# A change to a kernel

A Trainium2 kernel in raw Bass. Each change is traced through the code before it is run; then its result is given, and at the end why.

## The inputs

The reference program's inputs, by name, type and shape:

~~~text
x: float32 [50000, 128]
src: int32 [25000]
dst: int32 [25000]
edge_attr3_4x1: float32 [25000, 4, 1]
edge_attr_70: float32 [25000, 70]
L0_gnn_Wf: float32 [449, 128]
L0_gnn_bf: float32 [128]
L0_gnn_Wq: float32 [128, 128]
L0_gnn_Wk: float32 [128, 128]
L0_gnn_Wa: float32 [128, 1]
L0_gnn_Wu: float32 [128, 128]
L0_gnn_bu: float32 [128]
~~~

## The kernel

This version passes the check below. Parts that the changes do not touch are left out, as marked.

~~~python
from contextlib import ExitStack
import concourse.bass as bass
from concourse import mybir
F32 = mybir.dt.float32
F16 = mybir.dt.float16
I32 = mybir.dt.int32
ALU = mybir.AluOpType
ACT = mybir.ActivationFunctionType
N = 50000
E = 25000
D = 128
H = 4
HF = D // H
EF = 65
Q = 4
ST = Q * 128
NS = -(-E // ST)
NT = NS * Q
NP = NT * 128
HALF = NT // 2
TAIL = E - (NT - 1) * 128
ZP, ZR = 96, 11
ROWS = NS * ZP * ZR
ZK = 7
NZ = NS // ZK
assert NZ * ZK == NS
assert ROWS >= N + ST
AW = D + 4
XW = D + 1
EPS = 1e-5
C = 392
M = 128 * C
XROW = M
ZROW = M + 128
UR = ZROW + 8
B = 8
NB = C // B
CH = C // 2
SN = 512
SHIFT = 15
BIAS = 256
EP, EC = 125, 200
PAD_CODE = (N + BIAS) << SHIFT
PAD = 2.0 ** ((PAD_CODE >> 23) - 127) * (1 + (PAD_CODE & 0x7FFFFF) / 2.0 ** 23)
HI = 98
HG = 4
NHG = 2 * EC // HG
HR = 8
CODES = 25
R = 6
NCH = (N // 128) // R
NMAIN = NCH * R * 128
NREST = N - NMAIN
FLIPS = {k: 2 if k == 9 else 1 for k in range(1, 17)}
EARLY = [(k, j) for k in range(1, 10) for j in range(k - 1, -1, -1)]
PER_STEP = 9
TURN0 = len(EARLY) // PER_STEP
TURNS = 14
HIST0 = TURN0 + TURNS - 1
GROUPS = 4
HISTN = NHG // GROUPS
NSUM = 10
AHEAD = 9
def sort_before(k):
    return 1 + sum(FLIPS[i] + 2 * i + (2 if i >= 10 else 0) for i in range(1, k))
def sort_at(k):
    return k * (k - 1) // 2 % 2
# ... lines 68 to 73 left out
def build(nc, x, src, dst, e_in, ea_in, Wf, bf, Wq, Wk, Wa, Wu, bu, out):
    key_rows = nc.dram_tensor("key_rows", (NP,), I32).ap()
    agg = nc.dram_tensor("agg", (ROWS, AW), F32).ap()
    x1 = nc.dram_tensor("x1", (N, XW), F32).ap()
    edge_d = nc.dram_tensor("edge_d", (E, 8), F32).ap()
    sorted_d = nc.dram_tensor("sorted_d", (128 * SN,), F32).ap()
    row_of = nc.dram_tensor("row_of", (HI * 512,), I32).ap()
    u = [nc.dram_tensor(f"u{i}", (UR, D), F32).ap() for i in range(3)]
    total = [nc.dram_tensor(f"total{i}", (UR, D), F32).ap() for i in range(3)]
    with ExitStack() as ctx:
        def sb(name, shape, dt=F32, stage=None):
            return (stage or ctx).enter_context(nc.sbuf_tensor(name, shape, dt))
        def sem(name):
            return ctx.enter_context(nc.semaphore(name))
        psum = ctx.enter_context(nc.psum_tensor("psum", [128, 4096], F32))
# ... lines 89 to 92 left out
        after = sb("after", [128, 128])
# ... lines 94 to 99 left out
        before = sb("before", [128, Q, ST])
# ... lines 101 to 105 left out
        cont = sb("cont", [128, C])
        in_first = sb("in_first", [128, C])
        is_end = sb("is_end", [128, C])
        first_idx = sb("first_idx", [128, 1], I32)
        chain = sb("chain", [128, 128])
# ... lines 111 to 117 left out
        held = ctx.enter_context(ExitStack())
# ... lines 119 to 136 left out
        sign_lo = [sb(f"sign_lo{i}", [EP, HG, 512], F16, held) for i in range(HR)]
        four = [t[0:HI, :, :].rearrange("p g l -> p (g l)") for t in sign_lo]
        span_f, span_q, span_r = (four[i].bitcast(F32).rearrange("p (t l) -> p t l", t=2) for i in range(3))
        span_i = four[3].bitcast(I32).rearrange("p (t l) -> p t l", t=2)
        balance, cnt, cum = (four[4 + i][:, 0:1024].bitcast(F32) for i in range(3))
        row_i = four[7][:, 0:1024].bitcast(I32)
        base_sb = sb("base_sb", [HI, 1], F32, held)
# ... lines 144 to 176 left out
        hi_set, lo_set, counted, cnt_set, base_done, row_set, row_out = (sem(n) for n in (
            "hi_set", "lo_set", "counted", "cnt_set", "base_done", "row_set", "row_out"))
# ... lines 179 to 192 left out
        DECODE = HIST0 + 5
        PREFIX = HIST0 + 1 + HISTN
        with nc.Block() as block:
# ... lines 196 to 440 left out
            def _(v):
# ... lines 442 to 568 left out
                def spans():
                    v.wait_ge(base_done, 1)
                    v.tensor_copy(base_sb[:, :], side[0:HI, 0:1]).then_inc(cnt_set, 1)
                    v.wait_ge(cnt_set, 5)
                    v.tensor_scalar(span_f[:, 0, :], cum[:, :], base_sb[:, 0:1], -1.0, ALU.add, ALU.add
                                    ).then_inc(cnt_set, 1)
                    v.wait_ge(cnt_set, 6)
                    v.scalar_tensor_tensor(span_f[:, 1, :], span_f[:, 0, :], 1.0, cnt[:, :], ALU.add, ALU.subtract
                                           ).then_inc(cnt_set, 1)
                    v.wait_ge(cnt_set, 7)
                    v.tensor_scalar(span_i[:, :, :], span_f[:, :, :], 1.0 / C, None, ALU.mult).then_inc(cnt_set, 1)
                    v.wait_ge(cnt_set, 8)
                    v.tensor_copy(span_q[:, :, :], span_i[:, :, :]).then_inc(cnt_set, 1)
                    v.wait_ge(cnt_set, 9)
                    v.scalar_tensor_tensor(span_r[:, :, :], span_q[:, :, :], -float(C), span_f[:, :, :], ALU.mult, ALU.add
                                           ).then_inc(cnt_set, 1)
                    v.wait_ge(cnt_set, 10)
                    v.scalar_tensor_tensor(span_q[:, :, :], span_r[:, :, :], float(C), span_q[:, :, :], ALU.is_ge, ALU.add
                                           ).then_inc(cnt_set, 1)
                    v.tensor_scalar(span_r[:, :, :], span_r[:, :, :], 0.0, None, ALU.is_lt).then_inc(cnt_set, 1)
                    v.wait_ge(cnt_set, 12)
                    v.tensor_tensor(span_q[:, :, :], span_q[:, :, :], span_r[:, :, :], ALU.subtract).then_inc(cnt_set, 1)
                def rows_of_nodes():
                    v.wait_ge(cnt_set, 13)
                    v.tensor_tensor(span_r[:, 0, :], span_q[:, 0, :], span_q[:, 1, :], ALU.not_equal).then_inc(cnt_set, 1)
                    v.scalar_tensor_tensor(span_r[:, 1, :], span_q[:, 0, :], float(XROW), span_f[:, 0, :],
                                           ALU.add, ALU.subtract).then_inc(cnt_set, 1)
                    v.wait_ge(cnt_set, 15)
                    v.tensor_tensor(span_r[:, 1, :], span_r[:, 1, :], span_r[:, 0, :], ALU.mult).then_inc(cnt_set, 1)
                    v.wait_ge(cnt_set, 16)
                    v.tensor_tensor(span_f[:, 0, :], span_f[:, 0, :], span_r[:, 1, :], ALU.add).then_inc(cnt_set, 1)
                    v.tensor_scalar(span_r[:, 0, :], cnt[:, :], 0.0, None, ALU.is_equal).then_inc(cnt_set, 1)
                    v.wait_ge(cnt_set, 18)
                    v.tensor_scalar(span_r[:, 1, :], span_f[:, 0, :], -1.0, float(ZROW), ALU.mult, ALU.add
                                    ).then_inc(cnt_set, 1)
                    v.wait_ge(cnt_set, 19)
                    v.tensor_tensor(span_r[:, 1, :], span_r[:, 1, :], span_r[:, 0, :], ALU.mult).then_inc(cnt_set, 1)
                    v.wait_ge(cnt_set, 20)
                    v.tensor_tensor(row_i[:, :], span_f[:, 0, :], span_r[:, 1, :], ALU.add).then_inc(row_set, 1)
# ... lines 608 to 627 left out
                def chains():
                    v.wait_ge(key0_done, 1)
                    v.scalar_tensor_tensor(chain[:, :], side[:, 128:256], keyf[:, C - 1:C], after[:, :],
                                           ALU.is_equal, ALU.mult).then_inc(dec_set, 1)
                for s in range(NS):
# ... lines 633 to 653 left out
                    if s == PREFIX + 1:
                        chains()
                        spans()
                    if s == PREFIX + 2:
# ... lines 658 to 696 left out
        far_row = sb("far_row", [128, C], I32)
        wt = psum[:, 1024:1024 + C * H].rearrange("p (c h) -> p c h", h=H)
        inv_even = psum[:, 1024 + C * H:1024 + C * H + C * H // 2].rearrange("p (c h) -> p c h", h=H)
        inv_odd = sb("inv_odd", [128, C // 2, H])
        carry = bank[1][:, 0:D]
        inv_first = sb("inv_first", [128, H])
        cross_sum = sb("cross_sum", [128, D])
        held = ctx.enter_context(ExitStack())
# ... lines 705 to 710 left out
        xc = [sb(f"xc{i}", [128, R * XW], F32, held) for i in range(4)]
        ag = [sb(f"ag{i}", [128, R, AW], F32, held) for i in range(4)]
# ... lines 713 to 715 left out
        res = [sb(f"res{i}", [128, R, D], F32, held) for i in range(4)]
        normed = [sb(f"normed{i}", [128, R, XW], F32, held) for i in range(2)]
        stats = sb("stats", [128, R, 6], F32, held)
        mv = [sb(f"mv{i}", [128, R, 2], F32, held) for i in range(4)]
        log_v = [sb(f"log_v{i}", [128, R], F32, held) for i in range(2)]
        rstd = [sb(f"rstd{i}", [128, R], F32, held) for i in range(4)]
        shift = [sb(f"shift{i}", [128, R], F32, held) for i in range(4)]
        def shape(s):
            return (NREST, 1) if s == NCH else (128, R)
# ... lines 725 to 729 left out
        def norm_sems(tag):
            return (*(sem(tag + n) for n in ("res_set", "stat_set", "mv_set", "log_set", "rstd_set", "shift_set",
                                             "normed_set")), [sem(f"{tag}written{i}") for i in range(2)])
        def moments(v, s, sems):
            P, RR = shape(s)
# ... lines 735 to 743 left out
        def root(act, s, sems):
            P, RR = shape(s)
# ... lines 746 to 751 left out
        def shifts(v, s, sems):
            P, RR = shape(s)
            res_set, stat_set, mv_set, log_set, rstd_set, shift_set, normed_set, written = sems
            v.wait_ge(rstd_set, s + 1)
            v.scalar_tensor_tensor(shift[s % 4][0:P, 0:RR], mv[s % 4][0:P, 0:RR, 0], -1.0, rstd[s % 4][0:P, 0:RR],
                                   ALU.mult, ALU.mult).then_inc(shift_set, 1)
        def scale(act, s, sems, rows=None):
            P, RR = shape(s)
# ... lines 760 to 771 left out
        def put(sp, s, sems, to, w=D):
            P, RR = shape(s)
# ... lines 774 to 782 left out
        far_set, far_i_set = sem("n_far_set"), sem("n_far_i_set")
# ... lines 784 to 788 left out
        def node_sync(sp):
            for s in range(NCH + 1):
                P, RR = shape(s)
                if s >= 4:
                    sp.wait_ge(n_res, s - 3)
                sp.dma_start(xcv(s % 4, P, RR, D), chunk(x, s, D)).then_inc(chunk_in[s % 4], 16)
                sp.dma_start(ag[s % 4][0:P, 0:RR, :], chunk(agg, s, AW)).then_inc(chunk_in[s % 4], 16)
                if s >= 4:
                    put(sp, s - 4, n_sems, x1, XW)
            for s in range(NCH - 3, NCH + 1):
                put(sp, s, n_sems, x1, XW)
        def node_gpsimd(g):
            for c in range(C):
                g.indirect_dma_start(edge_s[:, c, :], None, edge_d[:, :], bass.IndirectOffsetOnAxis(
                    ap=edge_id[:, c:c + 1], axis=0)).then_inc(edge_in[c // CH], 16)
            for i in range(2):
                g.wait_ge(n_written[i], (NCH + 2 - i) // 2 * 16)
        def node_scalar(act):
            act.preload_act_table_set("natural_log_exp_and_others")
            for s in range(NCH + 4):
                if s <= NCH:
                    P, RR = shape(s)
                    act.wait_ge(chunk_in[s % 4], s // 4 * 32 + 32)
                    act.activation(decay[0:P, s % 4, 0:RR], ag[s % 4][0:P, 0:RR, D], ACT.Exp, scale=-1.0
                                   ).then_inc(decay_set, 1)
                if 2 <= s <= NCH + 2:
                    root(act, s - 2, n_sems)
                if s >= 3:
                    scale(act, s - 3, n_sems, fin_idx)
                if s <= NCH:
                    act.wait_ge(xa_turned, s + 1)
                    if s >= 1:
                        act.wait_ge(node_mm, s)
                    b = 4 * (s % 2)
                    for h in range(halves(s)):
                        c = min(RR - 4 * h, 4) * 128
                        act.copy(xa_t[:, h * 512:h * 512 + c], bank[b + h][:, 0:c]).then_inc(xa_t_set, 1)
        def node_tensor(pe):
            for s in range(NCH + 1):
                P, RR = shape(s)
                b = 4 * (s % 2)
                pe.wait_ge(xa_set, s + 1)
                for r in range(RR):
                    t = pe.transpose(bank[b + r // 4][:, r % 4 * 128:r % 4 * 128 + P], xa[0:P, r, :],
                                     ident[0:P, 0:P])
                t.then_inc(xa_turned, 1)
                if s >= 2:
                    pe.wait_ge(n_res, s - 1)
                for h in range(halves(s)):
                    c = min(RR - 4 * h, 4)
                    pe.matmul(bank[b + 2 + h][0:P, 0:c * 128], first_row[:, 0:P],
                              bu4[:, 0:c, :].rearrange("p r f -> p (r f)"), start=True, stop=False)
                pe.wait_ge(xa_t_set, s * 2 + halves(s))
                for r in range(RR):
                    o = bank[b + 2 + r // 4][0:P, r % 4 * 128:r % 4 * 128 + 128]
                    t = pe.matmul(o, xa_t[:, r * 128:r * 128 + P], wu[:, :], start=False,
                                  stop=(r % 4 == 3 or r == RR - 1))
                t.then_inc(node_mm, 1)
            pe.wait_ge(wt_set, 9)
            pe.matmul(bank[0][:, 0:H], chain[:, :], e_last[:, :], start=True, stop=True).then_inc(last_done, 1)
        def node_vector(v):
            def make_xa(s):
                P, RR = shape(s)
# ... lines 852 to 859 left out
            def make_res(s):
                P, RR = shape(s)
# ... lines 862 to 916 left out
        gx = [sb(f"gx{i}", [128, B * XW], F32, held) for i in range(4)]
        z_even = [sb(f"z_even{i}", [128, B // 2, D], F32, held) for i in range(2)]
        z_odd = [bank[i].rearrange("p (j f) -> p j f", f=D) for i in range(2)]
        shared = bank[7].rearrange("p (j f) -> p j f", f=D)
        last_z = sb("last_z", [128, D], F32, held)
        us = [sb(f"us{i}", [128, B, D], F32, held) for i in range(3)]
        tp = [sb(f"tp{i}", [128, B, D], F32, held) for i in range(3)]
        tn = [sb(f"tn{i}", [128, B, D], F32, held) for i in range(3)]
        first_u = sb("first_u", [128, D], F32, held)
        cross = sb("cross", [128, D], F32, held)
        g_in = [sem(f"h_g_in{i}") for i in range(4)]
        t_in = [sem(f"h_t_in{i}") for i in range(3)]
        u_out = [sem(f"h_u_out{i}") for i in range(3)]
        t_out = [sem(f"h_t_out{i}") for i in range(3)]
        (z_set, run_set, us_set, shared_set, tn_set, row_kept, first_in, last_kept, carried, x_set, x_out) = (
            sem("h_" + n) for n in ("z_set", "run_set", "us_set", "shared_set", "tn_set", "row_kept", "first_in",
                                    "last_kept", "carried", "x_set", "x_out"))
        def hop(h):
# ... lines 935 to 941 left out
            run0, x0 = h * C, h * 3
            t0 = (h - 1) * NB
            def slot(b, m, n):
                return n * ((NB - 1 - b % m) // m + 1) + b // m
            def rows(t, b):
                return t[0:M, :].rearrange("(p c) f -> p c f", c=C)[:, b * B:(b + 1) * B, :]
            def outs(i, n):
                return slot(i, 3, n + 1) * 16
            def by_head(t):
                return t.rearrange("p j (h f) -> p j h f", h=H)
            def per_head(w):
                return w.unsqueeze(3).to_broadcast([128, B // 2, H, HF])
            def half(t, i):
                return t.rearrange("p (j t) f -> p j t f", t=2)[:, :, i, :]
            def gxv(i):
                return gx[i][:, 0:B * width].rearrange("p (j f) -> p j f", j=B)
            with nc.Block() as block:
                @block.sync
                def _(sp):
                    if h == 0:
                        node_sync(sp)
                    for b in range(NB + 1):
                        if h and b < NB:
                            if b >= 3:
                                sp.wait_ge(tn_set, (t0 + b - 2) * 2)
                            sp.dma_start(tp[b % 3][:, :, :], rows(so_far, b)).then_inc(t_in[b % 3], 16)
                        if b >= 1:
                            k = b - 1
                            if h < 3:
                                sp.wait_ge(us_set, (done + k + 1) * 2)
                                sp.dma_start(rows(u[h], k), us[k % 3][:, :, :]).then_inc(u_out[k % 3], 16)
                            if h:
                                sp.wait_ge(tn_set, (t0 + k + 1) * 2)
                                sp.dma_start(rows(target, k), tn[k % 3][:, :, :]).then_inc(t_out[k % 3], 16)
                    sp.wait_ge(x_set, x0 + 3)
                    if h < 3:
                        sp.dma_start(u[h][XROW:XROW + 128, :], cross[:, :]).then_inc(x_out, 16)
                        for i in range(3):
                            sp.wait_ge(u_out[i], outs(i, h))
                    else:
                        sp.dma_start(target[XROW:XROW + 128, :], cross[:, :]).then_inc(x_out, 16)
                    if h:
                        for i in range(3):
                            sp.wait_ge(t_out[i], outs(i, h - 1))
                    sp.wait_ge(x_out, h * 16 + 16)
                @block.gpsimd
                def _(g):
                    if h == 0:
                        node_gpsimd(g)
                    for b in range(NB):
                        if b >= 4:
                            g.wait_ge(z_set, (done + b - 3) * 2)
                            if h == 0:
                                g.wait_ge(row_kept, b - 3)
                        for j in range(B):
                            c = b * B + j
                            if h == 0 and c % CH == 0:
                                g.wait_ge(far_i_set, c // CH + 1)
                            g.indirect_dma_start(gx[b % 4][:, j * width:(j + 1) * width], None, source[:, :],
                                                 bass.IndirectOffsetOnAxis(ap=idx[:, c:c + 1], axis=0)
                                                 ).then_inc(g_in[b % 4], 16)
                    for i in range(3):
                        if h < 3:
                            g.wait_ge(u_out[i], outs(i, h))
                        else:
                            g.wait_ge(t_out[i], outs(i, 2))
                    table = u[h] if h < 3 else target
                    g.indirect_dma_start(first_u[:, :], None, table[0:M, :],
                                         bass.IndirectOffsetOnAxis(ap=first_idx[:, 0:1], axis=0)
                                         ).then_inc(first_in, 16)
                    g.wait_ge(first_in, h * 16 + 16)
                @block.tensor
                def _(pe):
                    if h == 0:
                        node_tensor(pe)
                    pe.wait_ge(last_kept, h + 1)
                    pe.matmul(carry, chain[:, :], last_z[:, :], start=True, stop=True).then_inc(carried, 1)
                @block.scalar
                def _(act):
                    if h == 0:
                        node_scalar(act)
                    if h:
                        for b in range(NB):
                            for i in range(2):
                                n = (done + b) * 2 + i
                                act.wait_ge(us_set, n + 1)
                                if b or i:
                                    act.wait_ge(tn_set, (t0 + b) * 2 + i)
                                act.mul(shared, half(us[b % 3][:, :, :], i), share).then_inc(shared_set, 1)
                    else:
                        for b in range(NB):
                            act.wait_ge(g_in[b % 4], (slot(b, 4, h) + 1) * B * 16)
                            act.copy(far_row[:, b * B:(b + 1) * B], gxv(b % 4)[:, :, D].bitcast(I32)
                                     ).then_inc(row_kept, 1)
                @block.vector
                def _(v):
                    if h == 0:
                        node_vector(v)
                    def add_total(b, i):
                        if i == 0:
                            v.wait_ge(t_in[b % 3], slot(b, 3, h - 1) * 16 + 16)
                            if b >= 3:
                                v.wait_ge(t_out[b % 3], slot(b, 3, h - 1) * 16)
                        v.wait_ge(shared_set, (t0 + b) * 2 + i + 1)
                        v.tensor_tensor(half(tn[b % 3][:, :, :], i), shared, half(tp[b % 3][:, :, :], i), ALU.add
                                        ).then_inc(tn_set, 1)
                    for b in range(NB):
                        z = (z_even[b % 2][:, :, :], z_odd[b % 2])
                        was = z_odd[1 - b % 2]
                        v.wait_ge(g_in[b % 4], (slot(b, 4, h) + 1) * B * 16)
                        w = wt[:, b * B:(b + 1) * B, :]
                        for i in range(2):
                            v.tensor_tensor(by_head(z[i]), by_head(half(gxv(b % 4)[:, :, 0:D], i)),
                                            per_head(half(w, i)), ALU.mult).then_inc(z_set, 1)
                        if h and b >= 1:
                            add_total(b - 1, 0)
                        v.wait_ge(z_set, (done + b + 1) * 2)
                        for j in range(B):
                            c = b * B + j
                            if c == 0:
                                continue
                            prev = z[(j - 1) % 2][:, (j - 1) // 2, :] if j else was[:, B // 2 - 1, :]
                            here = z[j % 2][:, j // 2, :]
                            if c >= 2:
                                v.wait_ge(run_set, run0 + c - 1)
                            v.scalar_tensor_tensor(here, prev, cont[:, c:c + 1], here, ALU.mult, ALU.add
                                                   ).then_inc(run_set, 1)
                            if h and b >= 1 and j == 3:
                                add_total(b - 1, 1)
                        v.wait_ge(run_set, run0 + b * B + B - 1)
                        if b == NB - 1:
                            v.tensor_copy(last_z[:, :], z[1][:, B // 2 - 1, :]).then_inc(last_kept, 1)
                        if h < 3 and b >= 3:
                            v.wait_ge(u_out[b % 3], slot(b, 3, h) * 16)
                        if h and b >= 3:
                            v.wait_ge(shared_set, (t0 + b - 2) * 2)
                        cs = slice(b * B // 2, (b + 1) * B // 2)
                        for i, r in enumerate((inv_even[:, cs, :], inv_odd[:, cs, :])):
                            v.tensor_tensor(by_head(half(us[b % 3][:, :, :], i)), by_head(z[i]), per_head(r), ALU.mult
                                            ).then_inc(us_set, 1)
                    if h:
                        add_total(NB - 1, 0)
                        add_total(NB - 1, 1)
                    v.wait_ge(carried, h + 1)
                    v.tensor_tensor(cross[:, :].rearrange("p (h f) -> p h f", h=H),
                                    carry.rearrange("p (h f) -> p h f", h=H),
                                    inv_first[:, :].unsqueeze(2).to_broadcast([128, H, HF]), ALU.mult
                                    ).then_inc(x_set, 1)
                    v.wait_ge(x_set, x0 + 1)
                    v.scalar_tensor_tensor(cross_sum[:, :], cross[:, :], share, cross_sum[:, :], ALU.mult, ALU.add
                                           ).then_inc(run_set, 1)
                    v.wait_ge(first_in, h * 16 + 16)
                    v.wait_ge(run_set, run0 + C)
                    if h < 3:
                        v.tensor_tensor(cross[:, :], cross[:, :], first_u[:, :], ALU.add).then_inc(x_set, 2)
                    else:
                        v.tensor_tensor(cross[:, :], cross_sum[:, :], first_u[:, :], ALU.add).then_inc(x_set, 2)
        for h in range(4):
            hop(h)
        held.close()
        xc = [sb(f"o_xc{i}", [128, R * XW], F32, held) for i in range(4)]
        ag = [sb(f"o_ag{i}", [128, R, AW], F32, held) for i in range(4)]
        res = [sb(f"o_res{i}", [128, R, D], F32, held) for i in range(4)]
        normed = [sb(f"o_normed{i}", [128, R, D], F32, held) for i in range(2)]
        stats = sb("o_stats", [128, R, 6], F32, held)
        mv = [sb(f"o_mv{i}", [128, R, 2], F32, held) for i in range(4)]
        log_v = [sb(f"o_log_v{i}", [128, R], F32, held) for i in range(2)]
        rstd = [sb(f"o_rstd{i}", [128, R], F32, held) for i in range(4)]
        shift = [sb(f"o_shift{i}", [128, R], F32, held) for i in range(4)]
# ... lines 1111 to 1113 left out
        o_res, o_normed, o_written = o_sems[0], o_sems[6], o_sems[7]
        with nc.Block() as block:
            @block.sync
            def _(sp):
                for s in range(NCH + 1):
                    P, RR = shape(s)
                    if s >= 4:
                        sp.wait_ge(o_res, s - 3)
                    sp.dma_start(xcv(s % 4, P, RR, XW), chunk(x1, s, XW)).then_inc(o_in[s % 4], 16)
                    if s >= 4:
                        put(sp, s - 4, o_sems, out)
                for s in range(NCH - 3, NCH + 1):
                    put(sp, s, o_sems, out)
                for i in range(2):
                    sp.wait_ge(o_written[i], (NCH + 2 - i) // 2 * 16)
            @block.gpsimd
            def _(g):
                for s in range(NCH + 1):
                    P, RR = shape(s)
                    if s >= 4:
                        g.wait_ge(o_res, s - 3)
                    for r in range(RR):
                        at = fin_rest[:, :] if s == NCH else fin_idx[:, s * R + r:s * R + r + 1]
                        g.indirect_dma_start(ag[s % 4][0:P, r, 0:D], None, total[2][:, :],
                                             bass.IndirectOffsetOnAxis(ap=at, axis=0)).then_inc(o_row[s % 4], 16)
            @block.scalar
            def _(act):
                for s in range(NCH + 2):
                    if s <= NCH:
                        root(act, s, o_sems)
                    if s >= 1:
                        scale(act, s - 1, o_sems)
            @block.vector
            def _(v):
                for s in range(NCH + 2):
                    if s <= NCH:
                        P, RR = shape(s)
                        v.wait_ge(o_in[s % 4], s // 4 * 16 + 16)
                        v.wait_ge(o_row[s % 4], (s // 4 * R + RR) * 16)
                        if s >= 4:
                            v.wait_ge(o_normed, s - 3)
                        v.scalar_tensor_tensor(res[s % 4][0:P, 0:RR, :], xcv(s % 4, P, RR, XW)[:, :, 0:D], 2.0,
                                               ag[s % 4][0:P, 0:RR, 0:D], ALU.mult, ALU.add).then_inc(o_res, 1)
                        moments(v, s, o_sems)
                    if s >= 1:
                        shifts(v, s - 1, o_sems)
_INS = ['x', 'src', 'dst', 'edge_attr3_4x1', 'edge_attr_70', 'L0_gnn_Wf', 'L0_gnn_bf', 'L0_gnn_Wq', 'L0_gnn_Wk',
        'L0_gnn_Wa', 'L0_gnn_Wu', 'L0_gnn_bu']
def kernel(**inputs):
# ... lines 1163 to 1168 left out
    for name in _INS:
        a = _np.ascontiguousarray(inputs[name])
        arrays[f"in_{name}_dram"] = a
        args.append(nc.dram_tensor(f"in_{name}_dram", a.shape, _mybir.dt.from_np(a.dtype), kind="ExternalInput").ap())
    args.append(nc.dram_tensor("out_0_dram", (N, D), _mybir.dt.float32, kind="ExternalOutput").ap())
# ... lines 1174 to 1177 left out
~~~

## The check

Each version is built for the chip and then run in the instruction-level simulator with its race detector on. The run must end, and the outputs must be finite and agree with the reference within bounds. A version can fail by a data race, a semaphore race, a deadlock, NaN or inf, wrong values, a read of memory that it has not written, or a refusal by the build. The simulator fills memory that was never written with NaN and refuses most reads of bytes that still belong to an earlier tile. The race detector takes semaphore waits and drains, with what follows from them, as order. Queue order serves between TensorE's matmuls and transposes, except in the row-tile case below; on another engine it does not order a compute instruction's write after an earlier compute instruction's read, whatever the distance. It also counts as data races, when nothing orders them, two engines on one PSUM bank and 32-partition quadrant, reads included; two matmuls from different row tiles of one tiling mode into one bank and quadrant; and two Pool instructions in which different Q7 cores both read or both write the same 16 partitions, the cores being counted from each operand's start partition. A wait on an engine's compute instruction covers its earlier compute instructions. Most reads of SBUF or PSUM bytes last written under another tensor's name are refused, padding included.

## Change 1, to the kernel above

~~~diff
--- before.py
+++ after.py
@@ -30,8 +30,7 @@
 EPS = 1e-5
 C = 392
 M = 128 * C
-XROW = M
-ZROW = M + 128
+ZROW = M
 UR = ZROW + 8
 B = 8
 NB = C // B
@@ -135,11 +134,9 @@
         lo_up = sb("lo_up", [EP, 2 * EC], F32, held)
         hot_hi = [sb(f"hot_hi{i}", [EP, HG, HI], F16, held) for i in range(HR)]
         sign_lo = [sb(f"sign_lo{i}", [EP, HG, 512], F16, held) for i in range(HR)]
-        four = [t[0:HI, :, :].rearrange("p g l -> p (g l)") for t in sign_lo]
-        span_f, span_q, span_r = (four[i].bitcast(F32).rearrange("p (t l) -> p t l", t=2) for i in range(3))
-        span_i = four[3].bitcast(I32).rearrange("p (t l) -> p t l", t=2)
-        balance, cnt, cum = (four[4 + i][:, 0:1024].bitcast(F32) for i in range(3))
-        row_i = four[7][:, 0:1024].bitcast(I32)
+        four = [t[0:HI, :, :].rearrange("p g l -> p (g l)")[:, 0:1024] for t in sign_lo]
+        balance, cnt, cum, end_row, empty, to_zero = (four[i].bitcast(F32) for i in range(6))
+        row_i = four[6].bitcast(I32)
         base_sb = sb("base_sb", [HI, 1], F32, held)
         code = sb("code", [128, C], I32, held)
         first_n = sb("first_n", [128, 1], F32, held)
@@ -566,45 +563,20 @@
                     v.wait_ge(cnt_set, 2)
                     v.tensor_copy(cnt[:, 0:1], cum[:, 0:1]).then_inc(cnt_set, 1)
                     v.tensor_tensor(cnt[:, 1:512], cum[:, 1:512], cum[:, 0:511], ALU.subtract).then_inc(cnt_set, 1)
-                def spans():
+                def rows_of_nodes():
                     v.wait_ge(base_done, 1)
                     v.tensor_copy(base_sb[:, :], side[0:HI, 0:1]).then_inc(cnt_set, 1)
                     v.wait_ge(cnt_set, 5)
-                    v.tensor_scalar(span_f[:, 0, :], cum[:, :], base_sb[:, 0:1], -1.0, ALU.add, ALU.add
+                    v.tensor_scalar(end_row[:, :], cum[:, :], base_sb[:, 0:1], -1.0, ALU.add, ALU.add
                                     ).then_inc(cnt_set, 1)
-                    v.wait_ge(cnt_set, 6)
-                    v.scalar_tensor_tensor(span_f[:, 1, :], span_f[:, 0, :], 1.0, cnt[:, :], ALU.add, ALU.subtract
-                                           ).then_inc(cnt_set, 1)
+                    v.tensor_scalar(empty[:, :], cnt[:, :], 0.0, None, ALU.is_equal).then_inc(cnt_set, 1)
                     v.wait_ge(cnt_set, 7)
-                    v.tensor_scalar(span_i[:, :, :], span_f[:, :, :], 1.0 / C, None, ALU.mult).then_inc(cnt_set, 1)
+                    v.tensor_scalar(to_zero[:, :], end_row[:, :], -1.0, float(ZROW), ALU.mult, ALU.add
+                                    ).then_inc(cnt_set, 1)
                     v.wait_ge(cnt_set, 8)
-                    v.tensor_copy(span_q[:, :, :], span_i[:, :, :]).then_inc(cnt_set, 1)
+                    v.tensor_tensor(to_zero[:, :], to_zero[:, :], empty[:, :], ALU.mult).then_inc(cnt_set, 1)
                     v.wait_ge(cnt_set, 9)
-                    v.scalar_tensor_tensor(span_r[:, :, :], span_q[:, :, :], -float(C), span_f[:, :, :], ALU.mult, ALU.add
-                                           ).then_inc(cnt_set, 1)
-                    v.wait_ge(cnt_set, 10)
-                    v.scalar_tensor_tensor(span_q[:, :, :], span_r[:, :, :], float(C), span_q[:, :, :], ALU.is_ge, ALU.add
-                                           ).then_inc(cnt_set, 1)
-                    v.tensor_scalar(span_r[:, :, :], span_r[:, :, :], 0.0, None, ALU.is_lt).then_inc(cnt_set, 1)
-                    v.wait_ge(cnt_set, 12)
-                    v.tensor_tensor(span_q[:, :, :], span_q[:, :, :], span_r[:, :, :], ALU.subtract).then_inc(cnt_set, 1)
-                def rows_of_nodes():
-                    v.wait_ge(cnt_set, 13)
-                    v.tensor_tensor(span_r[:, 0, :], span_q[:, 0, :], span_q[:, 1, :], ALU.not_equal).then_inc(cnt_set, 1)
-                    v.scalar_tensor_tensor(span_r[:, 1, :], span_q[:, 0, :], float(XROW), span_f[:, 0, :],
-                                           ALU.add, ALU.subtract).then_inc(cnt_set, 1)
-                    v.wait_ge(cnt_set, 15)
-                    v.tensor_tensor(span_r[:, 1, :], span_r[:, 1, :], span_r[:, 0, :], ALU.mult).then_inc(cnt_set, 1)
-                    v.wait_ge(cnt_set, 16)
-                    v.tensor_tensor(span_f[:, 0, :], span_f[:, 0, :], span_r[:, 1, :], ALU.add).then_inc(cnt_set, 1)
-                    v.tensor_scalar(span_r[:, 0, :], cnt[:, :], 0.0, None, ALU.is_equal).then_inc(cnt_set, 1)
-                    v.wait_ge(cnt_set, 18)
-                    v.tensor_scalar(span_r[:, 1, :], span_f[:, 0, :], -1.0, float(ZROW), ALU.mult, ALU.add
-                                    ).then_inc(cnt_set, 1)
-                    v.wait_ge(cnt_set, 19)
-                    v.tensor_tensor(span_r[:, 1, :], span_r[:, 1, :], span_r[:, 0, :], ALU.mult).then_inc(cnt_set, 1)
-                    v.wait_ge(cnt_set, 20)
-                    v.tensor_tensor(row_i[:, :], span_f[:, 0, :], span_r[:, 1, :], ALU.add).then_inc(row_set, 1)
+                    v.tensor_tensor(row_i[:, :], end_row[:, :], to_zero[:, :], ALU.add).then_inc(row_set, 1)
                 def decode():
                     v.wait_ge(code_in, 16)
                     v.tensor_scalar(edge_id[:, :], code[:, :], (1 << SHIFT) - 1, None, ALU.bitwise_and
@@ -653,8 +625,6 @@
                         take_counts()
                     if s == PREFIX + 1:
                         chains()
-                        spans()
-                    if s == PREFIX + 2:
                         rows_of_nodes()
                     v.wait_ge(mm_done, s + 1)
                     v.tensor_scalar(neg[:, :], b_h[:, :], 0.0, None, ALU.min).then_inc(neg_set, 1)
@@ -922,14 +892,13 @@
         us = [sb(f"us{i}", [128, B, D], F32, held) for i in range(3)]
         tp = [sb(f"tp{i}", [128, B, D], F32, held) for i in range(3)]
         tn = [sb(f"tn{i}", [128, B, D], F32, held) for i in range(3)]
-        first_u = sb("first_u", [128, D], F32, held)
         cross = sb("cross", [128, D], F32, held)
         g_in = [sem(f"h_g_in{i}") for i in range(4)]
         t_in = [sem(f"h_t_in{i}") for i in range(3)]
         u_out = [sem(f"h_u_out{i}") for i in range(3)]
         t_out = [sem(f"h_t_out{i}") for i in range(3)]
-        (z_set, run_set, us_set, shared_set, tn_set, row_kept, first_in, last_kept, carried, x_set, x_out) = (
-            sem("h_" + n) for n in ("z_set", "run_set", "us_set", "shared_set", "tn_set", "row_kept", "first_in",
+        (z_set, run_set, us_set, shared_set, tn_set, row_kept, last_kept, carried, x_set, x_out) = (
+            sem("h_" + n) for n in ("z_set", "run_set", "us_set", "shared_set", "tn_set", "row_kept",
                                     "last_kept", "carried", "x_set", "x_out"))
         def hop(h):
             source = x1 if h == 0 else u[h - 1]
@@ -939,7 +908,7 @@
             so_far = (None, u[0], total[0], total[1])[h]
             target = total[h - 1] if h else None
             done = h * NB
-            run0, x0 = h * C, h * 3
+            run0 = h * C
             t0 = (h - 1) * NB
             def slot(b, m, n):
                 return n * ((NB - 1 - b % m) // m + 1) + b // m
@@ -955,159 +924,124 @@
                 return t.rearrange("p (j t) f -> p j t f", t=2)[:, :, i, :]
             def gxv(i):
                 return gx[i][:, 0:B * width].rearrange("p (j f) -> p j f", j=B)
-            with nc.Block() as block:
-                @block.sync
-                def _(sp):
-                    if h == 0:
-                        node_sync(sp)
-                    for b in range(NB + 1):
-                        if h and b < NB:
-                            if b >= 3:
-                                sp.wait_ge(tn_set, (t0 + b - 2) * 2)
-                            sp.dma_start(tp[b % 3][:, :, :], rows(so_far, b)).then_inc(t_in[b % 3], 16)
-                        if b >= 1:
-                            k = b - 1
-                            if h < 3:
-                                sp.wait_ge(us_set, (done + k + 1) * 2)
-                                sp.dma_start(rows(u[h], k), us[k % 3][:, :, :]).then_inc(u_out[k % 3], 16)
-                            if h:
-                                sp.wait_ge(tn_set, (t0 + k + 1) * 2)
-                                sp.dma_start(rows(target, k), tn[k % 3][:, :, :]).then_inc(t_out[k % 3], 16)
-                    sp.wait_ge(x_set, x0 + 3)
+            def hop_sync(sp):
+                if h == 1:
+                    sp.wait_ge(x_out, 16)
+                elif h:
+                    for i in range(3):
+                        sp.wait_ge(t_out[i], outs(i, h - 2))
+                for b in range(NB + 1):
+                    if h and b < NB:
+                        if h > 1 or b >= 3:
+                            sp.wait_ge(tn_set, (t0 + b - 2) * 2)
+                        sp.dma_start(tp[b % 3][:, :, :], rows(so_far, b)).then_inc(t_in[b % 3], 16)
+                    if b >= 1:
+                        k = b - 1
+                        if h < 3:
+                            sp.wait_ge(us_set, (done + k + 1) * 2)
+                            sp.dma_start(rows(u[h], k), us[k % 3][:, :, :]).then_inc(u_out[k % 3], 16)
+                        if h:
+                            sp.wait_ge(tn_set, (t0 + k + 1) * 2)
+                            sp.dma_start(rows(target, k), tn[k % 3][:, :, :]).then_inc(t_out[k % 3], 16)
+            def hop_gpsimd(g):
+                if h == 1:
+                    g.wait_ge(row_kept, NB)
+                for b in range(NB):
+                    if b >= 4:
+                        g.wait_ge(z_set, (done + b - 3) * 2)
+                        if h == 0:
+                            g.wait_ge(row_kept, b - 3)
+                    for j in range(B):
+                        c = b * B + j
+                        if h == 0 and c % CH == 0:
+                            g.wait_ge(far_i_set, c // CH + 1)
+                        g.indirect_dma_start(gx[b % 4][:, j * width:(j + 1) * width], None, source[:, :],
+                                             bass.IndirectOffsetOnAxis(ap=idx[:, c:c + 1], axis=0)
+                                             ).then_inc(g_in[b % 4], 16)
+                for i in range(3):
                     if h < 3:
-                        sp.dma_start(u[h][XROW:XROW + 128, :], cross[:, :]).then_inc(x_out, 16)
-                        for i in range(3):
-                            sp.wait_ge(u_out[i], outs(i, h))
+                        g.wait_ge(u_out[i], outs(i, h))
                     else:
-                        sp.dma_start(target[XROW:XROW + 128, :], cross[:, :]).then_inc(x_out, 16)
-                    if h:
-                        for i in range(3):
-                            sp.wait_ge(t_out[i], outs(i, h - 1))
-                    sp.wait_ge(x_out, h * 16 + 16)
-                @block.gpsimd
-                def _(g):
-                    if h == 0:
-                        node_gpsimd(g)
+                        g.wait_ge(t_out[i], outs(i, 2))
+                table = u[h] if h < 3 else target
+                g.wait_ge(x_set, 2 * h + 1)
+                g.indirect_dma_start(table[0:M, :], bass.IndirectOffsetOnAxis(ap=first_idx[:, 0:1], axis=0),
+                                     (cross if h < 3 else cross_sum)[:, :], None, compute_op=ALU.add).then_inc(x_out, 16)
+                g.wait_ge(x_out, h * 16 + 16)
+            def hop_tensor(pe):
+                pe.wait_ge(last_kept, h + 1)
+                pe.matmul(carry, chain[:, :], last_z[:, :], start=True, stop=True).then_inc(carried, 1)
+            def hop_scalar(act):
+                if h:
                     for b in range(NB):
-                        if b >= 4:
-                            g.wait_ge(z_set, (done + b - 3) * 2)
-                            if h == 0:
-                                g.wait_ge(row_kept, b - 3)
-                        for j in range(B):
-                            c = b * B + j
-                            if h == 0 and c % CH == 0:
-                                g.wait_ge(far_i_set, c // CH + 1)
-                            g.indirect_dma_start(gx[b % 4][:, j * width:(j + 1) * width], None, source[:, :],
-                                                 bass.IndirectOffsetOnAxis(ap=idx[:, c:c + 1], axis=0)
-                                                 ).then_inc(g_in[b % 4], 16)
-                    for i in range(3):
-                        if h < 3:
-                            g.wait_ge(u_out[i], outs(i, h))
-                        else:
-                            g.wait_ge(t_out[i], outs(i, 2))
-                    table = u[h] if h < 3 else target
-                    g.indirect_dma_start(first_u[:, :], None, table[0:M, :],
-                                         bass.IndirectOffsetOnAxis(ap=first_idx[:, 0:1], axis=0)
-                                         ).then_inc(first_in, 16)
-                    g.wait_ge(first_in, h * 16 + 16)
-                @block.tensor
-                def _(pe):
-                    if h == 0:
-                        node_tensor(pe)
-                    pe.wait_ge(last_kept, h + 1)
-                    pe.matmul(carry, chain[:, :], last_z[:, :], start=True, stop=True).then_inc(carried, 1)
-                @block.scalar
-                def _(act):
-                    if h == 0:
-                        node_scalar(act)
-                    if h:
-                        for b in range(NB):
-                            for i in range(2):
-                                n = (done + b) * 2 + i
-                                act.wait_ge(us_set, n + 1)
-                                if b or i:
-                                    act.wait_ge(tn_set, (t0 + b) * 2 + i)
-                                act.mul(shared, half(us[b % 3][:, :, :], i), share).then_inc(shared_set, 1)
-                    else:
-                        for b in range(NB):
-                            act.wait_ge(g_in[b % 4], (slot(b, 4, h) + 1) * B * 16)
-                            act.copy(far_row[:, b * B:(b + 1) * B], gxv(b % 4)[:, :, D].bitcast(I32)
-                                     ).then_inc(row_kept, 1)
-                @block.vector
-                def _(v):
-                    if h == 0:
-                        node_vector(v)
-                    def add_total(b, i):
-                        if i == 0:
-                            v.wait_ge(t_in[b % 3], slot(b, 3, h - 1) * 16 + 16)
-                            if b >= 3:
-                                v.wait_ge(t_out[b % 3], slot(b, 3, h - 1) * 16)
-                        v.wait_ge(shared_set, (t0 + b) * 2 + i + 1)
-                        v.tensor_tensor(half(tn[b % 3][:, :, :], i), shared, half(tp[b % 3][:, :, :], i), ALU.add
-                                        ).then_inc(tn_set, 1)
+                        for i in range(2):
+                            n = (done + b) * 2 + i
+                            act.wait_ge(us_set, n + 1)
+                            if b or i:
+                                act.wait_ge(tn_set, (t0 + b) * 2 + i)
+                            act.mul(shared, half(us[b % 3][:, :, :], i), share).then_inc(shared_set, 1)
+                else:
                     for b in range(NB):
-                        z = (z_even[b % 2][:, :, :], z_odd[b % 2])
-                        was = z_odd[1 - b % 2]
-                        v.wait_ge(g_in[b % 4], (slot(b, 4, h) + 1) * B * 16)
-                        w = wt[:, b * B:(b + 1) * B, :]
-                        for i in range(2):
-                            v.tensor_tensor(by_head(z[i]), by_head(half(gxv(b % 4)[:, :, 0:D], i)),
-                                            per_head(half(w, i)), ALU.mult).then_inc(z_set, 1)
-                        if h and b >= 1:
-                            add_total(b - 1, 0)
-                        v.wait_ge(z_set, (done + b + 1) * 2)
-                        for j in range(B):
-                            c = b * B + j
-                            if c == 0:
-                                continue
-                            prev = z[(j - 1) % 2][:, (j - 1) // 2, :] if j else was[:, B // 2 - 1, :]
-                            here = z[j % 2][:, j // 2, :]
-                            if c >= 2:
-                                v.wait_ge(run_set, run0 + c - 1)
-                            v.scalar_tensor_tensor(here, prev, cont[:, c:c + 1], here, ALU.mult, ALU.add
-                                                   ).then_inc(run_set, 1)
-                            if h and b >= 1 and j == 3:
-                                add_total(b - 1, 1)
-                        v.wait_ge(run_set, run0 + b * B + B - 1)
-                        if b == NB - 1:
-                            v.tensor_copy(last_z[:, :], z[1][:, B // 2 - 1, :]).then_inc(last_kept, 1)
-                        if h < 3 and b >= 3:
-                            v.wait_ge(u_out[b % 3], slot(b, 3, h) * 16)
-                        if h and b >= 3:
-                            v.wait_ge(shared_set, (t0 + b - 2) * 2)
-                        cs = slice(b * B // 2, (b + 1) * B // 2)
-                        for i, r in enumerate((inv_even[:, cs, :], inv_odd[:, cs, :])):
-                            v.tensor_tensor(by_head(half(us[b % 3][:, :, :], i)), by_head(z[i]), per_head(r), ALU.mult
-                                            ).then_inc(us_set, 1)
-                    if h:
-                        add_total(NB - 1, 0)
-                        add_total(NB - 1, 1)
-                    v.wait_ge(carried, h + 1)
-                    v.tensor_tensor(cross[:, :].rearrange("p (h f) -> p h f", h=H),
-                                    carry.rearrange("p (h f) -> p h f", h=H),
-                                    inv_first[:, :].unsqueeze(2).to_broadcast([128, H, HF]), ALU.mult
-                                    ).then_inc(x_set, 1)
-                    v.wait_ge(x_set, x0 + 1)
+                        act.wait_ge(g_in[b % 4], (slot(b, 4, h) + 1) * B * 16)
+                        act.copy(far_row[:, b * B:(b + 1) * B], gxv(b % 4)[:, :, D].bitcast(I32)
+                                 ).then_inc(row_kept, 1)
+            def hop_vector(v):
+                def add_total(b, i):
+                    if i == 0:
+                        v.wait_ge(t_in[b % 3], slot(b, 3, h - 1) * 16 + 16)
+                        if h > 1 or b >= 3:
+                            v.wait_ge(t_out[b % 3], slot(b, 3, h - 1) * 16)
+                    v.wait_ge(shared_set, (t0 + b) * 2 + i + 1)
+                    v.tensor_tensor(half(tn[b % 3][:, :, :], i), shared, half(tp[b % 3][:, :, :], i), ALU.add
+                                    ).then_inc(tn_set, 1)
+                for b in range(NB):
+                    z = (z_even[b % 2][:, :, :], z_odd[b % 2])
+                    was = z_odd[1 - b % 2]
+                    v.wait_ge(g_in[b % 4], (slot(b, 4, h) + 1) * B * 16)
+                    w = wt[:, b * B:(b + 1) * B, :]
+                    for i in range(2):
+                        v.tensor_tensor(by_head(z[i]), by_head(half(gxv(b % 4)[:, :, 0:D], i)),
+                                        per_head(half(w, i)), ALU.mult).then_inc(z_set, 1)
+                    if h and b >= 1:
+                        add_total(b - 1, 0)
+                    v.wait_ge(z_set, (done + b + 1) * 2)
+                    for j in range(B):
+                        c = b * B + j
+                        if c == 0:
+                            continue
+                        prev = z[(j - 1) % 2][:, (j - 1) // 2, :] if j else was[:, B // 2 - 1, :]
+                        here = z[j % 2][:, j // 2, :]
+                        if c >= 2:
+                            v.wait_ge(run_set, run0 + c - 1)
+                        v.scalar_tensor_tensor(here, prev, cont[:, c:c + 1], here, ALU.mult, ALU.add
+                                               ).then_inc(run_set, 1)
+                        if h and b >= 1 and j == 3:
+                            add_total(b - 1, 1)
+                    v.wait_ge(run_set, run0 + b * B + B - 1)
+                    if b == NB - 1:
+                        v.tensor_copy(last_z[:, :], z[1][:, B // 2 - 1, :]).then_inc(last_kept, 1)
+                    if h < 3 and b >= 3:
+                        v.wait_ge(u_out[b % 3], slot(b, 3, h) * 16)
+                    if h and b >= 3:
+                        v.wait_ge(shared_set, (t0 + b - 2) * 2)
+                    cs = slice(b * B // 2, (b + 1) * B // 2)
+                    for i, r in enumerate((inv_even[:, cs, :], inv_odd[:, cs, :])):
+                        v.tensor_tensor(by_head(half(us[b % 3][:, :, :], i)), by_head(z[i]), per_head(r), ALU.mult
+                                        ).then_inc(us_set, 1)
+                if h:
+                    add_total(NB - 1, 0)
+                    add_total(NB - 1, 1)
+                v.wait_ge(carried, h + 1)
+                v.tensor_tensor(cross[:, :].rearrange("p (h f) -> p h f", h=H),
+                                carry.rearrange("p (h f) -> p h f", h=H),
+                                inv_first[:, :].unsqueeze(2).to_broadcast([128, H, HF]), ALU.mult
+                                ).then_inc(x_set, 1)
+                if h:
+                    v.wait_ge(x_set, 2 * h)
                     v.scalar_tensor_tensor(cross_sum[:, :], cross[:, :], share, cross_sum[:, :], ALU.mult, ALU.add
-                                           ).then_inc(run_set, 1)
-                    v.wait_ge(first_in, h * 16 + 16)
-                    v.wait_ge(run_set, run0 + C)
-                    if h < 3:
-                        v.tensor_tensor(cross[:, :], cross[:, :], first_u[:, :], ALU.add).then_inc(x_set, 2)
-                    else:
-                        v.tensor_tensor(cross[:, :], cross_sum[:, :], first_u[:, :], ALU.add).then_inc(x_set, 2)
-        for h in range(4):
-            hop(h)
-        held.close()
-        xc = [sb(f"o_xc{i}", [128, R * XW], F32, held) for i in range(4)]
-        ag = [sb(f"o_ag{i}", [128, R, AW], F32, held) for i in range(4)]
-        res = [sb(f"o_res{i}", [128, R, D], F32, held) for i in range(4)]
-        normed = [sb(f"o_normed{i}", [128, R, D], F32, held) for i in range(2)]
-        stats = sb("o_stats", [128, R, 6], F32, held)
-        mv = [sb(f"o_mv{i}", [128, R, 2], F32, held) for i in range(4)]
-        log_v = [sb(f"o_log_v{i}", [128, R], F32, held) for i in range(2)]
-        rstd = [sb(f"o_rstd{i}", [128, R], F32, held) for i in range(4)]
-        shift = [sb(f"o_shift{i}", [128, R], F32, held) for i in range(4)]
+                                           ).then_inc(x_set, 1)
+            return hop_sync, hop_gpsimd, hop_tensor, hop_scalar, hop_vector
+        hops = [hop(h) for h in range(4)]
         o_in = [sem(f"o_in{i}") for i in range(4)]
         o_row = [sem(f"o_row{i}") for i in range(4)]
         o_sems = norm_sems("o_")
@@ -1115,6 +1049,9 @@
         with nc.Block() as block:
             @block.sync
             def _(sp):
+                node_sync(sp)
+                for hop_of in hops:
+                    hop_of[0](sp)
                 for s in range(NCH + 1):
                     P, RR = shape(s)
                     if s >= 4:
@@ -1128,6 +1065,9 @@
                     sp.wait_ge(o_written[i], (NCH + 2 - i) // 2 * 16)
             @block.gpsimd
             def _(g):
+                node_gpsimd(g)
+                for hop_of in hops:
+                    hop_of[1](g)
                 for s in range(NCH + 1):
                     P, RR = shape(s)
                     if s >= 4:
@@ -1138,6 +1078,9 @@
                                              bass.IndirectOffsetOnAxis(ap=at, axis=0)).then_inc(o_row[s % 4], 16)
             @block.scalar
             def _(act):
+                node_scalar(act)
+                for hop_of in hops:
+                    hop_of[3](act)
                 for s in range(NCH + 2):
                     if s <= NCH:
                         root(act, s, o_sems)
@@ -1145,6 +1088,9 @@
                         scale(act, s - 1, o_sems)
             @block.vector
             def _(v):
+                node_vector(v)
+                for hop_of in hops:
+                    hop_of[4](v)
                 for s in range(NCH + 2):
                     if s <= NCH:
                         P, RR = shape(s)
@@ -1157,6 +1103,11 @@
                         moments(v, s, o_sems)
                     if s >= 1:
                         shifts(v, s - 1, o_sems)
+            @block.tensor
+            def _(pe):
+                node_tensor(pe)
+                for hop_of in hops:
+                    hop_of[2](pe)
 _INS = ['x', 'src', 'dst', 'edge_attr3_4x1', 'edge_attr_70', 'L0_gnn_Wf', 'L0_gnn_bf', 'L0_gnn_Wq', 'L0_gnn_Wk',
         'L0_gnn_Wa', 'L0_gnn_Wu', 'L0_gnn_bu']
 def kernel(**inputs):
~~~

### Trace

1. Hunks in order.
- Constants: `XROW` goes, `ZROW = M`, and `UR = ZROW + 8` shrinks every `u` and `total` by 128 rows.
- `four`: now cut to `[:, 0:1024]`. balance, cnt, cum, end_row, empty and to_zero sit in sign_lo0..5, `row_i` in sign_lo6.
- `spans` is folded into a short `rows_of_nodes` counting on `cnt_set`, called at `PREFIX + 1`.
- `first_u` and `first_in` go, and `x0` goes, while `run0 = h * C` stays.
- Four hop blocks plus the output block become one block of per-engine functions. New boundary waits appear on `x_out`, `t_out`, `tn_set` and `row_kept`.
- The carry row is no longer stored at XROW. A GpSimd indirect DMA with `compute_op=ALU.add` adds it to `table[0:M]` at `first_idx`.
- The `cross_sum` update is under `if h:` and increments `x_set` instead of `run_set`.
- The `o_` buffers go, and the output phase reuses `xc`, `ag`, `res`, `normed` and the rest.

2. Does the shorter `cnt_set` chain count correctly? The two printed increments of take_counts follow `wait_ge(cnt_set, 2)`, giving 4. The base copy gives 5, and `wait_ge(cnt_set, 5)` precedes `end_row`, which gives 6. `empty` gives 7, the wait for 7 precedes `to_zero`, which gives 8. The multiply waits for 8 and gives 9, and the `row_i` add waits for 9. Each operand is written and waited for. Sizes: 1024 F16 is 512 F32, matching the `[HI, 512]` use.

3. Do balance, cnt and cum now overwrite ring slots still being read? NHG = 2*200/4 = 100, so if slots follow the group number modulo 8, group 96 uses slot 0 and group 99 slot 3. The balance is formed from the finished count, so PE should be done with all slots by then, but the earlier waits in take_counts are left out. The printed lines show no conflict.

4. Is the arithmetic of the carry kept? Before, a crossing node read `cross + first_u` from row XROW+q. Now `cross` is added to the row `first_idx` names, the same row the old code gathered into `first_u`. For h = 0, `u[0]` includes its carry before hop 1 reads it as `so_far`, so leaving h = 0 out of `cross_sum` matches. Hops 1 to 3 accumulate share*cross, and hop 3 adds `cross_sum` to `total[2]`. The Trainium skill's DMA page warns that duplicate destinations in one scatter lose addends. The formula of `first_idx` is left out. If it names a row inside each partition's own block of C rows, the 128 indices differ.

5. Is the accumulate legal and ordered? It is issued from GpSimd, which the DMA page requires for accumulation, from SBUF F32 to DRAM F32. Before it, g waits for `u_out[i] >= outs(i, h)`, for example 17*16 = 272 for i = 0 and 256 for i = 1 at h = 0, so all stores to `u[0]` have landed. The wait `x_set >= 2*h + 1` follows.

6. Does `x_set` match? h = 0 gives one increment: 1. h = 1 gives 2, then `wait_ge(x_set, 2)`, then 3. h = 2 gives 4 and 5, h = 3 gives 6 and 7. The g waits are 1, 3, 5, 7. These agree.

7. Do buffers survive the lost block ends? gx at hop 1: g has passed `x_set >= 1`, an increment v makes after every read of gx, and `row_kept >= NB` covers ScalarE's reads. us at b < 3: v first passes `g_in` of the new hop, and g issued those gathers after its `u_out` and `x_out` waits. That orders the reuse. cross: the same `x_out` wait by g precedes the new gathers, so v's next write of cross follows the DMA read.

8. Is tp[0] reused too early at hop 2, b = 0? The wait is `tn_set >= (49 - 2) * 2` = 94, while block 48 also used tp[0] and needs 98. The same queue already waited for `(0 + 48 + 1) * 2` = 98 before its last store of hop 1. That earlier wait closes it. tn[0] at hop 2 waits for `t_out[0] >= 17 * 16`, covering the store of block 48.

9. carry lies in bank 1. At b = 48, z_odd is bank 0, so PE's matmul writes bank 1 while v reads bank 0. v's read of bank 1 through `was` at j = 0 comes before `last_kept`. shared is bank 7. No conflict.

10. The increment moved off `run_set` removes one count per hop. Does the base `run0` still fit? In the column loop, `c == 0` does `continue`, and c = 1..391 each do `.then_inc(run_set, 1)`. That is 391 per hop. The removed cross_sum increment was the 392nd, which made `run0 = h * C` exact in the old version.
- Hop 0, run0 = 0: c = 1 gives 1, and c = 2 waits for 1. In a middle trip, c = 200 waits for 199, which is there. c = 391 waits for 390, then gives 391. The wait after block 48 is `0 + 48*8 + 7` = 391, met. Nothing else adds, because the cross_sum update is skipped at h = 0 and now increments x_set in any case.
- Hop 1, run0 = 392: c = 1 has no run wait and raises the value from 391 to 392. c = 2 executes `v.wait_ge(run_set, run0 + c - 1)` = 393. The value is 392.
- The only producers of `run_set` are the column instructions on v, and the next one stands behind this wait. The semaphore is created after node_vector, and the remaining helpers that take semaphores get others. So 393 never arrives.

11. Does another engine release v? ScalarE in hop 1 waits for `us_set >= (49 + 0) * 2 + 1` = 99, from v after block 0's columns. SyncE waits for `tn_set` after its first three tp loads. GpSimd gathers blocks 0..3, then waits at b = 4 for `z_set >= (49 + 1) * 2` = 100. v's two z multiplies of block 0 give 100, so it gathers block 4 and stops at b = 5 on 102. PE waits for `last_kept >= 2`. All stand behind v.

12. The output phase reuses `normed` at width XW where the old one had width D. scale and put are partly left out, put takes a width argument, and this is reached only after hop 3.

13. Ranking: the stalled `run_set` wait is certain on every schedule, in the second column of hop 1's first block. The unseen waits around the ring aliasing and the unseen `first_idx` are only possible concerns. Hop 0 traces cleanly. The forecast is that the run stops with VectorE waiting for 393 on a semaphore left at 392.

Verdict before the run: it deadlocks (chance of passing: 2 in 100).

### Result

The version deadlocked.

~~~text
DeadlockException: Deadlock detected!
simulate(): machine quiescent with 28 timeline(s) still parked — deadlock:
  core 0 I-13468: parked on SemWait { wait: SyncWait { sync_type: semaphore, id: 202, ant_name: Some("h_z_set"), wait_mode: sem_ge_imm, wait_value: Some(102), wait_reg: None }, receive_overhead_ns: 8 }
  core 0 I-19614: parked on SemWait { wait: SyncWait { sync_type: semaphore, id: 204, ant_name: Some("h_us_set"), wait_mode: sem_ge_imm, wait_value: Some(99), wait_reg: None }, receive_overhead_ns: 8 }
  core 0 I-24325: parked on SemWait { wait: SyncWait { sync_type: semaphore, id: 203, ant_name: Some("h_run_set"), wait_mode: sem_ge_imm, wait_value: Some(393), wait_reg: None }, receive_overhead_ns: 7 }
[cut]
~~~

## Trying a fix

Step 10 already found this fault. I-24325 is VectorE at `v.wait_ge(run_set, run0 + c - 1)`, hop 1, c = 2: 393 wanted, 392 reached. `h_z_set` 102 and `h_us_set` 99 are its followers from step 11. The message is cut after these three of 28.

~~~diff
--- before.py
+++ after.py
@@ -909,5 +909,5 @@
             target = total[h - 1] if h else None
             done = h * NB
-            run0 = h * C
+            run0 = h * (C - 1)
             t0 = (h - 1) * NB
             def slot(b, m, n):
~~~

Each hop makes 391 increments of `run_set`, so bases 0, 391, 782 and 1173 make every column wait count exactly the earlier columns, and the wait after block 48 meets its hop's last increment. Hops 1 to 3 and the output phase then run for the first time. The risks are the accumulating DMA, the left-out `first_idx` formula, and `normed` reused at width XW. The printed boundary waits trace cleanly, so a pass is more likely than not. Chance of passing: 79 in 100.

The patched version passed the check.

The run confirms that base `h * (C - 1)` lets all four hops and the output phase finish with accepted values; the patched version was not run on a chip. The patch cures the fault, adds no wait and gives up no part of the change. The forecast's "Hops 1 to 3 and the output phase then run for the first time" is false for hop 1: the failing run had already executed its c = 1 column.

## Why change 1 failed

The rule is that a wait for a count needs increments that add up to that count able to run before it. It follows from the code. Before the change, the `cross_sum` update supplied a 392nd `run_set` count in each hop, so the base `run0 = h * C` was exact although c = 0 adds nothing.

The Trainium skill's page "Debugging Trainium Hangs" lists unsatisfiable semaphore waits as a cause of hangs, so a chip would stall too (not run).

The trace in hindsight. The forecast was right, and step 10 decided it. Step 11's waits for GpSimd and ScalarE also match the message.

Step 11 is false in "SyncE waits for `tn_set` after its first three tp loads". In hop 1 it issues two loads, b = 0 and b = 1, then waits for `us_set` >= (49 + 0 + 1) * 2 = 100. It still stands behind VectorE. Step 13 is false in "in the second column": the wait is at c = 2, the third column counted from c = 0.

Steps 3, 4 and 12 rested partly on left-out lines, for the ring slots, `first_idx` and the wider `normed`. The patched version's pass settles those doubts for the simulator only.

To carry over. When an increment is moved from one semaphore to another, recount what remains per pass and compare it with every base, such as `run0`, used in later passes; the first pass, with base 0, can still run cleanly.
